# A change to a kernel

A Trainium2 kernel in Tile for eight cores. Each change is traced through the code before it is run; then its result is given, and at the end why.

## The inputs

From the reference program:

~~~python
kernel_name = 'mk_seq_postln_d1_jaxref_r8_65a276'
~~~

The reference program's inputs, by name, type and shape, before any split over the cores:

~~~text
L0_attn_hidden: bfloat16 [8, 256, 128]
L0_attn_W_in: bfloat16 [128, 1028]
L0_attn_dt_bias: bfloat16 [4]
L0_attn_A_log: bfloat16 [4]
L0_attn_norm_weight: bfloat16 [256]
L0_attn_W_out: bfloat16 [256, 128]
L0_ffn_shared_w1: bfloat16 [128, 512]
L0_ffn_shared_b1: bfloat16 [512]
L0_ffn_shared_w2: bfloat16 [512, 128]
L0_ffn_shared_b2: bfloat16 [128]
L0_ffn_router_w: bfloat16 [128, 8]
L0_ffn_router_b: bfloat16 [8]
L0_ffn_exp_w1: bfloat16 [8, 128, 512]
L0_ffn_exp_b1: bfloat16 [8, 512]
L0_ffn_exp_w2: bfloat16 [8, 512, 128]
L0_ffn_exp_b2: bfloat16 [8, 128]
~~~

## The kernel

This version passes the check below.

~~~python
import ml_dtypes
import numpy as np
from concourse import mybir
BF = mybir.dt.bfloat16
F32 = mybir.dt.float32
I32 = mybir.dt.int32
ACT = mybir.ActivationFunctionType
ALU = mybir.AluOpType
ENG = mybir.EngineType
PI = float(np.pi)
def input_shard_spec():
    return {"L0_attn_hidden": (("core_a", "core_b", "hbm"), None, None)}
def kernel(tc, ins, outs):
    nc = tc.nc
    out = outs[0]
    g = lambda n: ins[n]
    hid, W_in = g("L0_attn_hidden"), g("L0_attn_W_in")
    PE, ACTE, DVE, POOL, SP = nc.tensor, nc.scalar, nc.vector, nc.gpsimd, nc.sync
    u = np.arange(128)
    tri_np = (u[:, None] <= u[None, :]).astype(np.float32)
    mask_np = np.where(u[None, :] < u[:, None], -1e30, 0.0)
    hsel_np = (u[:, None] // 32 == np.arange(4)[None, :]).astype(np.float32)
    cb_np = np.concatenate([tri_np, np.ones((128, 128)), mask_np, hsel_np], axis=1)
    invf = (1.0 / 10000.0 ** (np.arange(32, dtype=np.float32) / 32)) / (2 * np.pi)
    cf_np = np.tile(invf, 4)[:, None].astype(np.float32).view(ml_dtypes.bfloat16)
    cb_d = nc.inline_tensor(np.concatenate([cb_np.astype(ml_dtypes.bfloat16), cf_np], axis=1), name="cb_const")
    with (
        tc.sbuf_pool(name="w", bufs=1) as wp,
        tc.sbuf_pool(name="a", bufs=1) as ap,
        tc.sbuf_pool(name="hs", bufs=4) as hsp,
        tc.psum_pool(name="ps", bufs=1) as ps,
        tc.manual_schedule(engines={ENG.Activation, ENG.DVE, ENG.PE, ENG.Pool, ENG.SP}),
    ):
        TT, TS, STT = DVE.tensor_tensor, DVE.tensor_scalar, DVE.scalar_tensor_tensor
        act, mm = ACTE.activation, PE.matmul
        def T(shape, dt, name):
            return ap.tile(shape, dt, name=name)
        def W(shape, name):
            return wp.tile(shape, BF, name=name)
        def P(shape, dt, name, tag):
            return ps.tile(shape, dt, name=name, tag=tag)
        x = W([128, 2, 128], "x")
        SP.dma_start(out=x[:], in_=hid[0].rearrange("(c p) d -> p c d", p=128))
        cb = W([128, 390], "cb")
        win = W([128, 516], "win")
        win2 = W([128, 512], "win2")
        ACTE.dma_start(out=win[:], in_=W_in[:, 512:1028])
        SP.dma_start(out=win2[:], in_=W_in[:, 0:512])
        SP.dma_start(out=cb[:], in_=cb_d[:, :])
        ACTE.preload_act_table_set("natural_log_exp_and_others")
        identb = W([128, 128], "identb")
        POOL.memset(identb[:], 1.0)
        POOL.affine_select(out=identb[:], in_=identb[:], pattern=[[-1, 128]], compare_op=ALU.is_equal, fill=0.0, base=0, channel_multiplier=1)
        dtb = W([1, 4], "dtb")
        POOL.dma_start(out=dtb[:], in_=g("L0_attn_dt_bias")[None, :])
        alog = W([128, 4], "alog")
        POOL.dma_start(out=alog[:], in_=g("L0_attn_A_log")[None, :].to_broadcast([128, 4]))
        consts = {}
        for nm, v in (("mhalf", -0.5), ("halfpi", PI / 2), ("eps6", 1e-6), ("eps5", 1e-5)):
            t = wp.tile([128, 1], F32, name=nm)
            POOL.memset(t[:], v)
            consts[nm] = t
        mhalf, halfpi, eps6, eps5 = (consts[k] for k in ("mhalf", "halfpi", "eps6", "eps5"))
        w1t = [W([128, 1, 512], "w1s"), W([128, 4, 512], "w1a"), W([128, 4, 512], "w1b")]
        wr = [W([128, 1, 512], "wrs"), W([128, 4, 512], "wra"), W([128, 4, 512], "wrb")]
        srcs = [g("L0_ffn_shared_w1")[None, :, :], g("L0_ffn_exp_w1")[0:4], g("L0_ffn_exp_w1")[4:8]]
        bsrc = [g("L0_ffn_shared_b1")[None, :], g("L0_ffn_exp_b1")[0:4], g("L0_ffn_exp_b1")[4:8]]
        w2t = [W([128, 1, 4, 128], "w2s"), W([128, 4, 4, 128], "w2a"), W([128, 4, 4, 128], "w2b")]
        w2src = [g("L0_ffn_shared_w2")[None, :, :], g("L0_ffn_exp_w2")[0:4], g("L0_ffn_exp_w2")[4:8]]
        wout = W([128, 2, 128], "wout")
        nw = W([128, 2], "nw")
        rwp = W([128, 8], "rwp")
        rwr = W([128, 8], "rwr")
        b2 = W([9, 128], "b2")
        def load_w1(k):
            n = srcs[k].shape[0]
            SP.dma_start(out=w1t[k][0:127], in_=srcs[k][:, 0:127, :].rearrange("e d f -> d e f"))
            SP.dma_start(out=wr[k][:], in_=srcs[k][:, 127, :][None, :, :].to_broadcast([128, n, 512]))
            SP.dma_start(out=w1t[k][127:128], in_=bsrc[k][None, :, :])
        load_w1(0)
        load_w1(1)
        SP.dma_start(out=wout[:], in_=g("L0_attn_W_out").rearrange("(c p) d -> p c d", p=128))
        SP.dma_start(out=nw[:], in_=g("L0_attn_norm_weight").rearrange("(c p) -> p c", p=128))
        SP.dma_start(out=rwp[0:127, :], in_=g("L0_ffn_router_w")[0:127, :])
        SP.dma_start(out=rwr[:], in_=g("L0_ffn_router_w")[127:128, :].to_broadcast([128, 8]))
        SP.dma_start(out=rwp[127:128, :], in_=g("L0_ffn_router_b")[None, :])
        SP.dma_start(out=w2t[0][:], in_=w2src[0].rearrange("e (p j) d -> p e j d", j=4))
        load_w1(2)
        for k in (1, 2):
            SP.dma_start(out=w2t[k][:], in_=w2src[k].rearrange("e (p j) d -> p e j d", j=4))
        SP.dma_start(out=b2[0:8, :], in_=g("L0_ffn_exp_b2")[:, :])
        SP.dma_start(out=b2[8:9, :], in_=g("L0_ffn_shared_b2")[None, :])
        def w1v(e):
            return w1t[0][:, 0, :] if e == 0 else w1t[1 + (e - 1) // 4][:, (e - 1) % 4, :]
        def w2v(e):
            return w2t[0][:, 0] if e == 0 else w2t[1 + (e - 1) // 4][:, (e - 1) % 4]
        def fold(e):
            k, i = (0, 0) if e == 0 else (1 + (e - 1) // 4, (e - 1) % 4)
            eng = DVE if e == 8 else POOL
            eng.tensor_tensor(out=w1t[k][0:127, i, :], in0=w1t[k][0:127, i, :], in1=wr[k][0:127, i, :], op=ALU.subtract)
        tri256, trib = cb[:, 0:256], cb[:, 0:128]
        onesb, maskb, hsel = cb[:, 128:256], cb[:, 256:384], cb[:, 384:388]
        cf = cb[:, 388:390].bitcast(F32)
        ones_row = W([1, 128], "ones_row")
        DVE.memset(ones_row[:], 1.0)
        xT = T([128, 258], BF, "xT")
        DVE.memset(xT[:, 256:258], 0.0)
        x1T = [T([128, 128], BF, f"x1T_{c}") for c in range(2)]
        for c in range(2):
            DVE.memset(x1T[c][96:128, :], 1.0)
        xt_ps = P([128, 256], BF, "xt_ps", "b0")
        for c in range(2):
            PE.transpose(xt_ps[:, c * 128:(c + 1) * 128], x[:, c, :], identb[:])
        DVE.tensor_copy(out=xT[:, 0:256], in_=xt_ps[:])
        dt_ps = P([128, 2, 2, 4], F32, "dt_ps", "b1")
        for sh in range(2):
            for c in range(2):
                mm(dt_ps[:, sh, c, :], lhsT=xT[:, sh + c * 128: sh + c * 128 + 128], rhs=win[:, 512:516],
                   start=(sh == 0 and c == 0), stop=False, skip_group_check=True)
        mm(dt_ps[:], lhsT=ones_row[:], rhs=dtb[0:1, None, None, :].to_broadcast([1, 2, 2, 4]), start=False, stop=True, skip_group_check=True)
        pb = P([128, 2, 256], F32, "pb", "b3")
        pc = P([128, 2, 256], F32, "pc", "b4")
        px = P([128, 2, 256], F32, "px", "b5")
        pz = P([128, 2, 256], F32, "pz", "b6")
        for eo in range(2):
            mm(pb[:, eo, :], lhsT=win[:, eo:256:2], rhs=xT[:, 0:256], start=True, stop=True)
        for eo in range(2):
            mm(pc[:, eo, :], lhsT=win[:, 256 + eo:512:2], rhs=xT[:, 0:256], start=True, stop=True)
        for c in range(2):
            mm(pz[:, c, :], lhsT=win2[:, c * 128:(c + 1) * 128], rhs=xT[:, 0:256], start=True, stop=True)
        vm = T([128, 2, 2, 4], F32, "vm")
        TS(out=vm[:], in0=dt_ps[:], scalar1=40.0, scalar2=None, op0=ALU.min)
        ee = T([128, 2, 2, 4], F32, "ee")
        act(ee[:], vm[:], ACT.Exp)
        ll = T([128, 2, 2, 4], F32, "ll")
        act(ll[:], ee[:], ACT.Ln, bias=1.0)
        eA = T([128, 4], F32, "eA")
        act(eA[:], alog[:], ACT.Exp)
        ACTE.preload_act_table_set("silu_and_others")
        dth = T([128, 2, 4], BF, "dth")
        TT(out=dth[:], in0=dt_ps[:, 0], in1=ll[:, 0], op=ALU.max)
        dt = T([128, 2, 2, 4], F32, "dt")
        TT(out=dt[:], in0=dt_ps[:], in1=ll[:], op=ALU.max)
        dtl = T([128, 2, 4], BF, "dtl")
        TT(out=dtl[:], in0=dt[:, 0], in1=dth[:], op=ALU.subtract)
        eAb = eA[:, None, :].to_broadcast([128, 2, 4])
        dta = T([128, 2, 4], BF, "dta")
        STT(out=dta[:], in0=dt[:, 0], scalar=-1.0, in1=eAb, op0=ALU.mult, op1=ALU.mult)
        ndta = T([128, 2, 4], BF, "ndta")
        TT(out=ndta[:], in0=dt[:, 0], in1=eAb, op=ALU.mult)
        cum = [P([128, 128], F32, f"cum{c}", ["b2", "b0"][c]) for c in range(2)]
        for c in range(2):
            steps = [(t, b) for t in (dth, dtl) for b in range(c + 1)]
            for n, (t, b) in enumerate(steps):
                for h in range(4):
                    mm(cum[c][32 * h:32 * h + 32, :], lhsT=t[:, b, h:h + 1].to_broadcast([128, 32]), rhs=(trib if b == c else onesb),
                       start=(n == 0), stop=(n == len(steps) - 1), skip_group_check=True, tile_position=(0, 32 * h))
        bc = T([128, 2, 4, 128], BF, "bc")
        DVE.tensor_copy(out=bc[:, :, 0:2, :].rearrange("p c e t -> p e c t"), in_=pb[:].rearrange("p e (c t) -> p e c t", c=2))
        act(bc[:, :, 2:4, :].rearrange("p c e t -> p e c t"), pc[:].rearrange("p e (c t) -> p e c t", c=2), ACT.Copy)
        sz = T([128, 2, 256], BF, "sz")
        act(sz[:], pz[:], ACT.Silu)
        sn = [T([128, 128], BF, f"sn{c}") for c in range(2)]
        cs = [T([128, 128], BF, f"cs{c}") for c in range(2)]
        S2PI = 2 * PI * (1 - 2.0 ** -22)
        ki = [T([128, 128], I32, f"ki{c}") for c in range(2)]
        fr = [T([128, 128], F32, f"fr{c}") for c in range(2)]
        fa = [T([128, 128], F32, f"fa{c}") for c in range(2)]
        for c in range(2):
            TS(out=ki[c][:], in0=cum[c][:], scalar1=cf, scalar2=None, op0=ALU.mult)
        for c in range(2):
            STT(out=fr[c][:], in0=cum[c][:], scalar=cf, in1=ki[c][:], op0=ALU.mult, op1=ALU.subtract)
            act(sn[c][:], fr[c][:], ACT.Sin, scale=S2PI)
            STT(out=fa[c][:], in0=fr[c][:], scalar=-1.0, in1=fr[c][:], op0=ALU.mult, op1=ALU.max)
            act(cs[c][:], fa[c][:], ACT.Sin, scale=-S2PI, bias=halfpi[:, 0:1])
        ACTE.preload_act_table_set("natural_log_exp_and_others")
        for c in range(2):
            mm(px[:, c, :], lhsT=xT[:, c * 128:(c + 1) * 128], rhs=win2[:, 256:512], start=True, stop=True)
        D = T([128, 3, 4, 128], BF, "D")
        q_ps = P([128, 2, 4], F32, "q_ps", "b2")
        prod = T([128, 2, 2, 128], BF, "prod")
        def decay(k, tag):
            sb, tb = ((0, 0), (0, 1), (1, 1))[k]
            da = P([128, 4, 128], F32, f"da{k}", tag)
            steps = [(trib, ndta[:, sb, :, None].to_broadcast([128, 4, 128]))]
            if sb == tb:
                steps.append((identb[:], maskb[:, None, :].to_broadcast([128, 4, 128])))
            else:
                steps.append((onesb, dta[:, sb, :, None].to_broadcast([128, 4, 128])))
            for n, (l, r) in enumerate(steps):
                mm(da[:], lhsT=l, rhs=r, start=(n == 0), stop=False, skip_group_check=True)
            for h in range(4):
                mm(da[:, h, :], lhsT=dta[:, tb, h:h + 1].to_broadcast([128, 128]), rhs=trib, start=False, stop=(h == 3), skip_group_check=True)
            return da
        def rope_products(c):
            p1 = T([128, 4, 128], BF, f"p1_{c}")
            p2 = T([128, 4, 128], BF, f"p2_{c}")
            TT(out=p2[:], in0=bc[:, c], in1=sn[c][:, None, :].to_broadcast([128, 4, 128]), op=ALU.mult)
            TT(out=p1[:], in0=bc[:, c], in1=cs[c][:, None, :].to_broadcast([128, 4, 128]), op=ALU.mult)
            return p1, p2
        er = T([128, 2, 2, 128], BF, "er")
        orr = T([128, 2, 2, 128], BF, "orr")
        def rope_sums(c, p1, p2):
            TT(out=er[:, c], in0=p1[:, 0::2, :], in1=p2[:, 1::2, :], op=ALU.subtract)
            TT(out=orr[:, c], in0=p2[:, 0::2, :], in1=p1[:, 1::2, :], op=ALU.add)
        def qprod():
            for c in range(2):
                POOL.tensor_tensor(out=prod[:, c], in0=bc[:, c, 0:2, :], in1=bc[:, c, 2:4, :], op=ALU.mult)
            for c in range(2):
                for eo in range(2):
                    mm(q_ps[:, c, :], lhsT=prod[:, c, eo, :], rhs=hsel, start=(c == 0 and eo == 0), stop=(eo == 1), skip_group_check=True)
        whh = T([128, 2, 4], F32, "whh")
        gq = T([128, 2, 4], F32, "gq")
        xw = T([128, 2, 4, 64], BF, "xw")
        xg = T([128, 2, 4, 64], BF, "xg")
        def weigh(c, dst, wt):
            TT(out=dst[:, c], in0=px[:, c, :].rearrange("p (h q) -> p h q", h=4), in1=wt[:, c, :, None].to_broadcast([128, 4, 64]), op=ALU.mult)
        da0 = decay(0, "b7")
        qprod()
        da1 = decay(1, "b0")
        POOL.tensor_tensor(out=whh[:], in0=dt[:, 0], in1=dt[:, 1], op=ALU.add)
        POOL.tensor_scalar(out=whh[:], in0=whh[:], scalar1=0.5, scalar2=None, op0=ALU.mult)
        pA = rope_products(0)
        rope_sums(0, *pA)
        STT(out=gq[:], in0=q_ps[:], scalar=-0.5, in1=dt[:, 1], op0=ALU.mult, op1=ALU.mult)
        pB = rope_products(1)
        M = T([128, 3, 4, 128], BF, "M")
        s = [P([128, 3, 128], F32, f"s{h}", ["b3", "b4", "b6", "b1"][h]) for h in range(4)]
        def scores(sb, t0, t1, col):
            for k, t in enumerate((er, orr)):
                for h in range(4):
                    rs = slice(32 * h, 32 * h + 32)
                    mm(s[h][:, col:col + t1 - t0, :], lhsT=t[rs, sb, 0, :], rhs=t[rs, t0:t1, 1, :], start=(k == 0), stop=(k == 1), skip_group_check=True, tile_position=(32 * h, 0))
        fold(0)
        fold(1)
        scores(0, 0, 1, 0)
        weigh(0, xw, whh)
        weigh(0, xg, gq)
        act(D[:, 0], da0[:], ACT.Exp)
        act(D[:, 1], da1[:], ACT.Exp)
        yT = [P([128, 2, 128], F32, f"yT{c}", ["b7", "b5"][c]) for c in range(2)]
        def y_first(c):
            for pr in range(2):
                mm(yT[c][:, pr, :], lhsT=xg[:, c, 2 * pr:2 * pr + 2, :], rhs=identb[:], start=(pr == 0), stop=False, skip_group_check=True)
        def y_add(c, blk, sb, h, stop):
            po = slice(64 * (h % 2), 64 * (h % 2) + 64)
            mm(yT[c][po, h // 2, :], lhsT=xw[:, sb, h, :], rhs=M[:, blk, h, :], start=False, stop=stop, skip_group_check=True)
        da2 = decay(2, "b2")
        act(D[:, 2], da2[:], ACT.Exp)
        y_first(0)
        for h in range(4):
            TT(out=M[:, 0, h, :], in0=s[h][:, 0, :], in1=D[:, 0, h, :], op=ALU.mult)
        for h in range(4):
            y_add(0, 0, 0, h, True)
        nwf = wp.tile([128, 2], F32, name="nwf")
        POOL.tensor_copy(out=nwf[:], in_=nw[:])
        wo = W([128, 2, 128], "wo")
        for k in range(2):
            act(wo[:, k, :], wout[:, k, :], ACT.Copy, scale=nwf[:, k:k + 1])
        fold(2)
        MB = lambda h: TT(out=M[:, 1:3, h, :], in0=s[h][:, 1:3, :], in1=D[:, 1:3, h, :], op=ALU.mult)
        yg = [T([128, 2, 128], BF, f"yg{c}") for c in range(2)]
        sq = [T([128, 2, 128], BF, f"sq{c}") for c in range(2)]
        o_ps = [P([128, 128], F32, f"o{c}", ["b0", "b5"][c]) for c in range(2)]
        ss_ps = [P([128, 1], F32, f"ss{c}", ["b2", "b0"][c]) for c in range(2)]
        small = lambda nm: T([128, 1], F32, nm)
        r1 = [T([128, 128], F32, f"r1{c}") for c in range(2)]
        x1b = [T([128, 128], BF, f"x1b{c}") for c in range(2)]
        def gate(c):
            TT(out=yg[c][:], in0=yT[c][:], in1=sz[:, :, c * 128:(c + 1) * 128], op=ALU.mult)
        def oproj(c):
            for k in range(2):
                mm(o_ps[c][:], lhsT=yg[c][:, k, :], rhs=wo[:, k, :], start=(k == 0), stop=(k == 1))
            for k in range(2):
                mm(ss_ps[c][:], lhsT=sq[c][:, k, :], rhs=onesb[:, 0:1], start=(k == 0), stop=(k == 1))
        def rsqrt_act(src, scale, eps, nm):
            l, r = small("l" + nm), small("r" + nm)
            act(l[:], src, ACT.Ln, scale=scale, bias=eps[:, 0:1])
            act(r[:], l[:], ACT.Exp, scale=-0.5)
            return r
        def rsqrt_pool(src, scale, eps, nm):
            l, r = small("l" + nm), small("r" + nm)
            TS(out=l[:], in0=src, scalar1=scale, scalar2=eps, op0=ALU.mult, op1=ALU.add)
            POOL.tensor_tensor(out=r[:], in0=l[:], in1=mhalf[:], op=ALU.pow)
            return r
        def stats(src, nm):
            st, mv = T([128, 6], F32, f"st{nm}"), T([128, 2], F32, f"mv{nm}")
            DVE.bn_stats(out=st[:], in_=src)
            DVE.bn_aggr(out=mv[:], in_=st[:])
            return mv
        def norm(out_, src, mv, r):
            TS(out=out_, in0=src, scalar1=mv[:, 0:1], scalar2=r[:, 0:1], op0=ALU.subtract, op1=ALU.mult)
        def resid(c, r):
            STT(out=r1[c][:], in0=o_ps[c][:], scalar=r[:, 0:1], in1=x[:, c], op0=ALU.mult, op1=ALU.add)
        def tr(c, tag):
            xp = P([128, 128], BF, f"x1t{c}", tag)
            PE.transpose(xp[:], x1b[c][:], identb[:])
            DVE.tensor_copy(out=x1T[c][0:127, :], in_=xp[0:127, :])
        TT(out=er[:, 1], in0=pB[0][:, 0::2, :], in1=pB[1][:, 1::2, :], op=ALU.subtract)
        gate(0)
        act(sq[0][:], yg[0][:], ACT.Square)
        TT(out=orr[:, 1], in0=pB[1][:, 0::2, :], in1=pB[0][:, 1::2, :], op=ALU.add)
        oproj(0)
        scores(0, 1, 2, 1)
        scores(1, 1, 2, 2)
        rr = rsqrt_act(ss_ps[0][:], 1.0 / 256, eps6, "ra")
        weigh(1, xw, whh)
        resid(0, rr)
        mv = stats(r1[0][:], "a")
        rr = rsqrt_act(mv[:, 1:2], 1.0, eps5, "la")
        ACTE.preload_act_table_set("gelu_and_others")
        MB(0)
        norm(x1b[0][:], r1[0][:], mv, rr)
        MB(1)
        tr(0, "b2")
        weigh(1, xg, gq)
        MB(2)
        MB(3)
        fold(3)
        POOL.tensor_tensor(out=rwp[0:127, :], in0=rwp[0:127, :], in1=rwr[0:127, :], op=ALU.subtract)
        for e in (4, 5, 6, 7):
            fold(e)
        acc = [T([128, 128], F32, f"acc{c}") for c in range(2)]
        every = [wp.tile([64, 8, 256], BF, name=f"every{c}") for c in range(2)]
        items = [(c, e) for c in range(2) for e in range(9)]
        hts = {}
        cbn, cbb = {}, {}
        ybank = {}
        def ffn1(i):
            c, e = items[i]
            hp = P([128, 4, 128], F32, f"h_{c}_{e}", ["b3", "b4", "b6"][i % 3])
            for j in range(4):
                mm(hp[:, j, :], lhsT=w1v(e)[:, j::4], rhs=x1T[c][:], start=True, stop=True)
            ht = hsp.tile([128, 4, 128], BF, name=f"ht_{c}_{e}", tag="ht")
            act(ht[:], hp[:], ACT.Gelu)
            hts[i] = ht
        def ffn2(i):
            c, e = items[i]
            if i % 2 == 0:
                ybank[0] = P([128, 2, 128], F32, f"y_{i}", ["b7", "b2", "b1"][(i // 2) % 3])
            yp = ybank[0][:, i % 2, :]
            ht = hts.pop(i)
            for j in range(4):
                mm(yp, lhsT=ht[:, j, :], rhs=w2v(e)[:, j, :], start=(j == 0), stop=(j == 3))
            def add():
                if e == 0:
                    TT(out=acc[c][:], in0=yp, in1=x1b[c][:], op=ALU.add)
                else:
                    STT(out=acc[c][:], in0=yp, scalar=cbn[c][:, e - 1:e], in1=acc[c][:], op0=ALU.mult, op1=ALU.add)
            return add
        def router1(c):
            lg = P([128, 8], F32, f"lg{c}", "b0")
            mm(lg[:], lhsT=x1T[c][:], rhs=rwp[:], start=True, stop=True)
            mx = T([128, 8], F32, f"mx{c}")
            DVE.max(out=mx[:], in_=lg[:])
            df = T([128, 8], F32, f"df{c}")
            TS(out=df[:], in0=lg[:], scalar1=mx[:, 0:1], scalar2=None, op0=ALU.subtract)
            th = T([128, 8], F32, f"th{c}")
            act(th[:], df[:], ACT.Tanh, scale=0.5)
            return lg, mx, th
        def router2(c, lg, mx, th):
            om = T([128, 8], F32, f"om{c}")
            TS(out=om[:], in0=th[:], scalar1=-1.0, scalar2=1.0, op0=ALU.mult, op1=ALU.add)
            DVE.reciprocal(out=om[:], in_=om[:])
            zz, se, dn, rc = small(f"zz{c}"), small(f"se{c}"), small(f"dn{c}"), small(f"rc{c}")
            ex = T([128, 8], F32, f"ex{c}")
            STT(out=ex[:], in0=th[:], scalar=1.0, in1=om[:], op0=ALU.add, op1=ALU.mult, accum_out=zz[:])
            em = T([128, 8], F32, f"em{c}")
            STT(out=em[:], in0=lg[:], scalar=mx[:, 1:2], in1=ex[:], op0=ALU.is_ge, op1=ALU.mult, accum_out=se[:])
            STT(out=dn[:], in0=zz[:], scalar=1e-9, in1=se[:], op0=ALU.mult, op1=ALU.add)
            DVE.reciprocal(out=rc[:], in_=dn[:])
            cn = T([128, 8], F32, f"cn{c}")
            TS(out=cn[:], in0=em[:], scalar1=rc[:, 0:1], scalar2=None, op0=ALU.mult)
            cx = T([128, 9], BF, f"cx{c}")
            POOL.memset(cx[:, 8:9], 1.0)
            DVE.tensor_copy(out=cx[:, 0:8], in_=cn[:])
            cbn[c], cbb[c] = cn, cx
        ct = [T([9, 128], BF, f"ct{c}") for c in range(2)]
        def bias2a(c):
            ctp = P([9, 128], BF, f"ctp{c}", "b0")
            PE.transpose(ctp[:], cbb[c][:], identb[:])
            DVE.tensor_copy(out=ct[c][:], in_=ctp[:])
        def bias2b(c):
            by = P([128, 128], F32, f"by{c}", "b0")
            mm(by[:], lhsT=ct[c][:], rhs=b2[:], start=True, stop=True)
            TT(out=acc[c][:], in0=by[:], in1=acc[c][:], op=ALU.add)
        mine = [T([128, 128], BF, f"mine{c}") for c in range(2)]
        def send(c):
            with tc.collective(replica_groups=[list(range(8))], shared_outs=[every[c][:]], sems=1) as col:
                (recv,) = col.sems
                col.remote_dma_broadcast_einops(every[c][:], mine[c][:], remote_sem=recv, repeat="R (a b) f -> S a R (b f)", sizes={"b": 2})
                col.wait_inc(recv, 16, acquire=[every[c][:]])
            SP.dma_start(out=out[:, c * 128:(c + 1) * 128, :].rearrange("r (a b) d -> a r (b d)", b=2), in_=every[c][:])
        adds = {}
        st = {}
        def step(i):
            if i + 2 < len(items):
                ffn1(i + 2)
            adds[i] = ffn2(i)
        ffn1(0)
        ffn1(1)
        mk_th = router1(0)
        y_first(1)
        for h in range(4):
            y_add(1, 1, 0, h, False)
            y_add(1, 2, 1, h, True)
        step(0)
        gate(1)
        router2(0, *mk_th)
        step(1)
        act(sq[1][:], yg[1][:], ACT.Square)
        fold(8)
        adds[0]()
        step(2)
        oproj(1)
        rr = rsqrt_pool(ss_ps[1][:], 1.0 / 256, 1e-6, "rb")
        adds[1]()
        step(3)
        adds[2]()
        resid(1, rr)
        mv = stats(r1[1][:], "b")
        rr = rsqrt_pool(mv[:, 1:2], 1.0, 1e-5, "lb")
        adds[3]()
        step(4)
        step(5)
        norm(x1b[1][:], r1[1][:], mv, rr)
        tr(1, "b5")
        adds[4]()
        adds[5]()
        step(6)
        bias2a(0)
        step(7)
        bias2b(0)
        adds[6]()
        adds[7]()
        step(8)
        mk_th = router1(1)
        step(9)
        adds[8]()
        mv = stats(acc[0][:], "fa")
        rr = rsqrt_pool(mv[:, 1:2], 1.0, 1e-5, "fa")
        router2(1, *mk_th)
        adds[9]()
        step(10)
        step(11)
        norm(mine[0][:], acc[0][:], mv, rr)
        send(0)
        adds[10]()
        adds[11]()
        step(12)
        bias2a(1)
        step(13)
        bias2b(1)
        adds[12]()
        adds[13]()
        step(14)
        step(15)
        adds[14]()
        adds[15]()
        ACTE.preload_act_table_set("natural_log_exp_and_others")
        step(16)
        adds[16]()
        step(17)
        adds[17]()
        mv = stats(acc[1][:], "fb")
        rr = rsqrt_act(mv[:, 1:2], 1.0, eps5, "fb")
        norm(mine[1][:], acc[1][:], mv, rr)
        send(1)
~~~

## The check

Each version is built for the chip and then run in the instruction-level simulator with its race detector on. The run must end, and the outputs must be finite and agree with the reference within bounds. A version can fail by a data race, a semaphore race, a deadlock, NaN or inf, wrong values, a read of memory that it has not written, or a refusal by the build. The simulator fills memory that was never written with NaN and refuses most reads of bytes that still belong to an earlier tile. Tile gives a tile its slot at its first write; tiles of one tag take their slots in the order in which the code first writes them, while other ready work may be reordered; a deadlock over slots is found when the kernel is built.

## Change 1, to the kernel above

~~~diff
--- before.py
+++ after.py
@@ -108,10 +108,21 @@
         x1T = [T([128, 128], BF, f"x1T_{c}") for c in range(2)]
         for c in range(2):
             DVE.memset(x1T[c][96:128, :], 1.0)
+        mvx, mx2 = [], []
+        def xstats(c):
+            st = T([128, 6], F32, f"stx{c}")
+            DVE.bn_stats(out=st[:], in_=x[:, c, :])
+            mv = T([128, 2], F32, f"mvx{c}")
+            DVE.bn_aggr(out=mv[:], in_=st[:])
+            m2 = T([128, 1], F32, f"mx2{c}")
+            TS(out=m2[:], in0=mv[:, 0:1], scalar1=2.0, scalar2=None, op0=ALU.mult)
+            mvx.append(mv)
+            mx2.append(m2)
         xt_ps = P([128, 256], BF, "xt_ps", "b0")
         for c in range(2):
             PE.transpose(xt_ps[:, c * 128:(c + 1) * 128], x[:, c, :], identb[:])
         DVE.tensor_copy(out=xT[:, 0:256], in_=xt_ps[:])
+        xstats(0)
         dt_ps = P([128, 2, 2, 4], F32, "dt_ps", "b1")
         for sh in range(2):
             for c in range(2):
@@ -216,6 +227,7 @@
         def weigh(c, dst, wt):
             TT(out=dst[:, c], in0=px[:, c, :].rearrange("p (h q) -> p h q", h=4), in1=wt[:, c, :, None].to_broadcast([128, 4, 64]), op=ALU.mult)
         da0 = decay(0, "b7")
+        fold(0)
         qprod()
         da1 = decay(1, "b0")
         POOL.tensor_tensor(out=whh[:], in0=dt[:, 0], in1=dt[:, 1], op=ALU.add)
@@ -231,7 +243,6 @@
                 for h in range(4):
                     rs = slice(32 * h, 32 * h + 32)
                     mm(s[h][:, col:col + t1 - t0, :], lhsT=t[rs, sb, 0, :], rhs=t[rs, t0:t1, 1, :], start=(k == 0), stop=(k == 1), skip_group_check=True, tile_position=(32 * h, 0))
-        fold(0)
         fold(1)
         scores(0, 0, 1, 0)
         weigh(0, xw, whh)
@@ -262,7 +273,7 @@
         yg = [T([128, 2, 128], BF, f"yg{c}") for c in range(2)]
         sq = [T([128, 2, 128], BF, f"sq{c}") for c in range(2)]
         o_ps = [P([128, 128], F32, f"o{c}", ["b0", "b5"][c]) for c in range(2)]
-        ss_ps = [P([128, 1], F32, f"ss{c}", ["b2", "b0"][c]) for c in range(2)]
+        ss_ps = [P([128, 1], F32, f"ss{c}", ["b2", "b1"][c]) for c in range(2)]
         small = lambda nm: T([128, 1], F32, nm)
         r1 = [T([128, 128], F32, f"r1{c}") for c in range(2)]
         x1b = [T([128, 128], BF, f"x1b{c}") for c in range(2)]
@@ -271,6 +282,7 @@
         def oproj(c):
             for k in range(2):
                 mm(o_ps[c][:], lhsT=yg[c][:, k, :], rhs=wo[:, k, :], start=(k == 0), stop=(k == 1))
+        def sumsq(c):
             for k in range(2):
                 mm(ss_ps[c][:], lhsT=sq[c][:, k, :], rhs=onesb[:, 0:1], start=(k == 0), stop=(k == 1))
         def rsqrt_act(src, scale, eps, nm):
@@ -290,35 +302,62 @@
             return mv
         def norm(out_, src, mv, r):
             TS(out=out_, in0=src, scalar1=mv[:, 0:1], scalar2=r[:, 0:1], op0=ALU.subtract, op1=ALU.mult)
-        def resid(c, r):
+        def ostats(c):
+            mvo = stats(o_ps[c][:], f"o{c}")
+            junk = T([128, 128], BF, f"junk{c}")
+            sxo = small(f"sxo{c}")
+            STT(out=junk[:], in0=o_ps[c][:], scalar=2.0 / 128, in1=x[:, c, :], op0=ALU.mult, op1=ALU.mult, accum_out=sxo[:])
+            nc2 = small(f"nc2{c}")
+            STT(out=nc2[:], in0=mvo[:, 0:1], scalar=mx2[c][:, 0:1], in1=sxo[:], op0=ALU.mult, op1=ALU.subtract)
+            return mvo, nc2
+        def varsum(c, r, mvo, nc2):
+            t1, var = small(f"t1{c}"), small(f"var{c}")
+            STT(out=t1[:], in0=mvo[:, 1:2], scalar=r[:, 0:1], in1=nc2[:], op0=ALU.mult, op1=ALU.subtract)
+            STT(out=var[:], in0=t1[:], scalar=r[:, 0:1], in1=mvx[c][:, 1:2], op0=ALU.mult, op1=ALU.add)
+            return var
+        def resid(c, r, mvo):
             STT(out=r1[c][:], in0=o_ps[c][:], scalar=r[:, 0:1], in1=x[:, c], op0=ALU.mult, op1=ALU.add)
+            m = small(f"m1{c}")
+            STT(out=m[:], in0=mvo[:, 0:1], scalar=r[:, 0:1], in1=mvx[c][:, 0:1], op0=ALU.mult, op1=ALU.add)
+            return m
+        fill_n = [0]
+        def fill(n, tag):
+            f = P([128, 512], F32, f"fill{fill_n[0]}", tag)
+            fill_n[0] += 1
+            for _ in range(n):
+                mm(f[:], lhsT=identb[:], rhs=win2[:], start=True, stop=True)
         def tr(c, tag):
             xp = P([128, 128], BF, f"x1t{c}", tag)
             PE.transpose(xp[:], x1b[c][:], identb[:])
             DVE.tensor_copy(out=x1T[c][0:127, :], in_=xp[0:127, :])
+        fill(2, "b2")
         TT(out=er[:, 1], in0=pB[0][:, 0::2, :], in1=pB[1][:, 1::2, :], op=ALU.subtract)
         gate(0)
         act(sq[0][:], yg[0][:], ACT.Square)
         TT(out=orr[:, 1], in0=pB[1][:, 0::2, :], in1=pB[0][:, 1::2, :], op=ALU.add)
         oproj(0)
         scores(0, 1, 2, 1)
+        sumsq(0)
         scores(1, 1, 2, 2)
         rr = rsqrt_act(ss_ps[0][:], 1.0 / 256, eps6, "ra")
+        mvo = ostats(0)
         weigh(1, xw, whh)
-        resid(0, rr)
-        mv = stats(r1[0][:], "a")
-        rr = rsqrt_act(mv[:, 1:2], 1.0, eps5, "la")
+        var = varsum(0, rr, *mvo)
+        m1 = resid(0, rr, mvo[0])
+        rr = rsqrt_act(var[:], 1.0, eps5, "la")
         ACTE.preload_act_table_set("gelu_and_others")
+        fill(6, "b2")
         MB(0)
-        norm(x1b[0][:], r1[0][:], mv, rr)
+        TS(out=x1b[0][:], in0=r1[0][:], scalar1=m1[:, 0:1], scalar2=rr[:, 0:1], op0=ALU.subtract, op1=ALU.mult)
         MB(1)
         tr(0, "b2")
         weigh(1, xg, gq)
         MB(2)
         MB(3)
         fold(3)
+        fold(4)
         POOL.tensor_tensor(out=rwp[0:127, :], in0=rwp[0:127, :], in1=rwr[0:127, :], op=ALU.subtract)
-        for e in (4, 5, 6, 7):
+        for e in (5, 6, 7):
             fold(e)
         acc = [T([128, 128], F32, f"acc{c}") for c in range(2)]
         every = [wp.tile([64, 8, 256], BF, name=f"every{c}") for c in range(2)]
@@ -336,7 +375,9 @@
             hts[i] = ht
         def ffn2(i):
             c, e = items[i]
-            if i % 2 == 0:
+            if i == 17:
+                ybank[0] = P([128, 2, 128], F32, f"y_{i}", "b5")
+            elif i % 2 == 0:
                 ybank[0] = P([128, 2, 128], F32, f"y_{i}", ["b7", "b2", "b1"][(i // 2) % 3])
             yp = ybank[0][:, i % 2, :]
             ht = hts.pop(i)
@@ -360,21 +401,28 @@
             return lg, mx, th
         def router2(c, lg, mx, th):
             om = T([128, 8], F32, f"om{c}")
-            TS(out=om[:], in0=th[:], scalar1=-1.0, scalar2=1.0, op0=ALU.mult, op1=ALU.add)
-            DVE.reciprocal(out=om[:], in_=om[:])
             zz, se, dn, rc = small(f"zz{c}"), small(f"se{c}"), small(f"dn{c}"), small(f"rc{c}")
             ex = T([128, 8], F32, f"ex{c}")
+            em = T([128, 8], F32, f"em{c}")
+            cn = T([128, 8], F32, f"cn{c}")
+            cx = T([128, 9], BF, f"cx{c}")
+            cbn[c], cbb[c] = cn, cx
+            POOL.memset(cx[:, 8:9], 1.0)
+            TS(out=om[:], in0=th[:], scalar1=-1.0, scalar2=1.0, op0=ALU.mult, op1=ALU.add)
+            yield
+            DVE.reciprocal(out=om[:], in_=om[:])
+            yield
             STT(out=ex[:], in0=th[:], scalar=1.0, in1=om[:], op0=ALU.add, op1=ALU.mult, accum_out=zz[:])
-            em = T([128, 8], F32, f"em{c}")
+            yield
             STT(out=em[:], in0=lg[:], scalar=mx[:, 1:2], in1=ex[:], op0=ALU.is_ge, op1=ALU.mult, accum_out=se[:])
+            yield
             STT(out=dn[:], in0=zz[:], scalar=1e-9, in1=se[:], op0=ALU.mult, op1=ALU.add)
+            yield
             DVE.reciprocal(out=rc[:], in_=dn[:])
-            cn = T([128, 8], F32, f"cn{c}")
+            yield
             TS(out=cn[:], in0=em[:], scalar1=rc[:, 0:1], scalar2=None, op0=ALU.mult)
-            cx = T([128, 9], BF, f"cx{c}")
-            POOL.memset(cx[:, 8:9], 1.0)
-            DVE.tensor_copy(out=cx[:, 0:8], in_=cn[:])
-            cbn[c], cbb[c] = cn, cx
+            TS(out=cx[:, 0:8], in0=em[:], scalar1=rc[:, 0:1], scalar2=None, op0=ALU.mult)
+            yield
         ct = [T([9, 128], BF, f"ct{c}") for c in range(2)]
         def bias2a(c):
             ctp = P([9, 128], BF, f"ctp{c}", "b0")
@@ -399,68 +447,82 @@
             adds[i] = ffn2(i)
         ffn1(0)
         ffn1(1)
-        mk_th = router1(0)
+        lmt = router1(0)
+        r2 = router2(0, *lmt)
         y_first(1)
         for h in range(4):
             y_add(1, 1, 0, h, False)
             y_add(1, 2, 1, h, True)
+        gate(1)
+        TT(out=sq[1][:], in0=yg[1][:], in1=yg[1][:], op=ALU.mult)
         step(0)
-        gate(1)
-        router2(0, *mk_th)
+        oproj(1)
+        sumsq(1)
+        xstats(1)
+        next(r2)
+        rr = rsqrt_pool(ss_ps[1][:], 1.0 / 256, 1e-6, "rb")
+        next(r2)
+        mvo = ostats(1)
+        next(r2)
         step(1)
-        act(sq[1][:], yg[1][:], ACT.Square)
+        next(r2)
+        next(r2)
+        next(r2)
+        var = varsum(1, rr, *mvo)
+        next(r2)
+        rr2 = rsqrt_pool(var[:], 1.0, 1e-5, "lb")
+        m1 = resid(1, rr, mvo[0])
+        adds[0]()
+        adds[1]()
+        step(2)
+        TS(out=x1b[1][:], in0=r1[1][:], scalar1=m1[:, 0:1], scalar2=rr2[:, 0:1], op0=ALU.subtract, op1=ALU.mult)
+        step(3)
+        step(4)
+        tr(1, "b5")
         fold(8)
-        adds[0]()
-        step(2)
-        oproj(1)
-        rr = rsqrt_pool(ss_ps[1][:], 1.0 / 256, 1e-6, "rb")
-        adds[1]()
-        step(3)
         adds[2]()
-        resid(1, rr)
-        mv = stats(r1[1][:], "b")
-        rr = rsqrt_pool(mv[:, 1:2], 1.0, 1e-5, "lb")
         adds[3]()
-        step(4)
         step(5)
-        norm(x1b[1][:], r1[1][:], mv, rr)
-        tr(1, "b5")
+        lmt = router1(1)
+        r2 = router2(1, *lmt)
         adds[4]()
+        next(r2)
+        step(6)
+        next(r2)
         adds[5]()
-        step(6)
+        next(r2)
+        next(r2)
         bias2a(0)
         step(7)
         bias2b(0)
+        next(r2)
         adds[6]()
+        next(r2)
         adds[7]()
+        next(r2)
         step(8)
-        mk_th = router1(1)
         step(9)
         adds[8]()
         mv = stats(acc[0][:], "fa")
+        adds[9]()
         rr = rsqrt_pool(mv[:, 1:2], 1.0, 1e-5, "fa")
-        router2(1, *mk_th)
-        adds[9]()
         step(10)
+        bias2a(1)
         step(11)
+        bias2b(1)
+        adds[10]()
         norm(mine[0][:], acc[0][:], mv, rr)
         send(0)
-        adds[10]()
         adds[11]()
-        step(12)
-        bias2a(1)
-        step(13)
-        bias2b(1)
-        adds[12]()
-        adds[13]()
-        step(14)
-        step(15)
-        adds[14]()
-        adds[15]()
+        for i in (12, 14):
+            step(i)
+            step(i + 1)
+            adds[i]()
+            adds[i + 1]()
         ACTE.preload_act_table_set("natural_log_exp_and_others")
         step(16)
+        step(17)
         adds[16]()
-        step(17)
         adds[17]()
         mv = stats(acc[1][:], "fb")
         rr = rsqrt_act(mv[:, 1:2], 1.0, eps5, "fb")
~~~

### Trace

**Step 1. Hunks in order.**
- `xstats(c)`: new SBUF tiles `stx`, `mvx`, `mx2`; DVE reads `x`. `xstats(0)` runs after the `xT` copy.
- `fold(0)` moves ahead of `qprod()` on Pool.
- `ss1` moves from tag b0 to b1.
- `oproj` is split; `sumsq(c)` holds the `ss_ps` matmuls.
- `ostats`, `varsum` and a new `resid` give mean and variance algebraically.
- `fill(n, tag)`: `[128, 512]` F32 in b2, once with 2 and once with 6 matmuls.
- Chunk 0's tail uses `var`, `m1`; `fold(4)` moves.
- `ffn2(17)` takes a bank of its own, tag b5.
- `router2` becomes a generator.
- The main sequence is reordered: `gate(1)`, the `sq[1]` square on DVE, `router1(1)`, the adds and the bias steps.

**Step 2. xstats.** `x` is written by the first SP DMA, and the PE transposes already read it. `bn_stats` takes 128 bf16 columns into F32 `[128, 6]`; `bn_aggr` gives mean and variance. `T` and `TS` exist before the definition. `mvx[0]` and `mx2[0]` are appended by `xstats(0)`, before `ostats(0)`. Index 1 comes from `xstats(1)`, which precedes `ostats(1)` and `varsum(1, ...)`. The names `mx20`, `mx21` do not clash with the router's `mx0`, `mx1`; `stx0` and `mvx0` are also unused elsewhere.

**Step 3. fold(0), fold(4).** Does Pool stall in a cycle? `fold(0)` needs only the `load_w1(0)` DMAs, issued by SP with no wait on compute. `qprod` then follows. `ffn1(0)` comes later in the code, so the fold precedes the read. `fold(4)` through `fold(7)` still stand before any `ffn1`.

**Step 4. Variance algebra.** `sxo` accumulates `o * 2/128 * x`, twice the mean product. `nc2 = mean_o * 2 mean_x - sxo`, which is -2 cov. `t1 = var_o * r - nc2 = r var_o + 2 cov`. `var = t1 * r + var_x`, exactly the variance of `x + r o`. `m = mean_o * r + mean_x`. The final `(r1 - m1) * rr` matches the old `norm`. The accumulation is a sum along the free dimension, as the router's `zz` needs it. Each STT has at most one PSUM tensor (`o_ps`), which meets the VectorE limit of one PSUM tensor input that the Trainium skill gives on its PSUM page. `sxo` is F32, though `junk` is bf16; no accumulator is narrow.

**Step 5. Tag b2.** First writes: `cum0`, `q_ps`, `da2`, `fill0`, `ss0`, `fill1`, `x1t0`, `y_2`, `y_8`, `y_14`. `fill0` needs `act(D[:, 2], da2[:], ACT.Exp)`, traced earlier. `ss0` needs only the PE fill matmuls to end. `fill1` needs the Ln read of `ss0`, which precedes it on ACT and depends on `sumsq(0)`, before it on PE. `x1t0` follows `fill1`. A fill tile has no reader; its accessors are its own matmuls. Its size is 2048 bytes, one bank, with N = 512; `identb` and `win2` are both written. The fills cannot reach an output.

**Step 6. Tag b1.** Order: `dt_ps`, `s3`, `ss1`, `y_4`, `y_10`, `y_16`. `ss1` is written in `sumsq(1)`; the last reader of `s3` is `MB(3)`, issued on DVE much earlier. Its own reader is the DVE `TS` in `rsqrt_pool`, before `step(4)` writes `y_4`.

**Step 7. Tag b0.** Order: `xt_ps`, `cum1`, `da1`, `o0`, `lg0`, `lg1`, `ctp0`, `by0`, `ctp1`, `by1`. `o0` is last read by `ostats(0)` and `resid(0)`, before `router1(0)`. `lg0` is last read by `em`, the fourth `next`, just after `step(1)`. `lg1` comes after `step(5)`. Could `ctp0` wait for a reader of `lg1` that stands behind it? Before `bias2a(0)` there are four `next(r2)` calls; the fourth emits `em`, the last read of `lg1`. That closes it by exactly one call. `by0` is read in `bias2b(0)`, before `ctp1` at `bias2a(1)`.

**Step 8. Tag b5.** Order: `px`, `yT1`, `o1`, `x1t1`, `y_17`. `gate(1)` reads `yT1` before `oproj(1)`. `ostats(1)` and `resid(1)` read `o1` before `tr(1, "b5")`. The copy out of `x1t1` precedes `step(17)`. `yp = ybank[0][:, 1, :]` lies inside `[128, 2, 128]`, and the unwritten half is not read.

**Step 9. y banks.** `y_0` (b7) serves items 0 and 1; `adds[0]` and `adds[1]` come before `step(2)`, and b7 returns at `step(6)`. `y_2`'s adds come before `step(5)`, b2 returns at `step(8)`. `y_4`'s adds 4 and 5 precede `step(10)`. `y_6`'s 6 and 7 precede `step(12)`; `y_8`'s 8 and 9 precede `step(14)`. `y_10`'s 10 and 11 precede `step(16)`. In each case the adds stand before the reuse in code order. `adds[0]` may overlap a later same-bank PE write only if Tile left it unordered, but both are in one tile, and it follows `step(1)` as well.

**Step 10. Generators.** There are seven yields. The first generator gets three `next` calls, then three after `step(1)`, then one after `varsum`: seven, so `cn` and `cx` are emitted before `adds[1]()`. The second gets 1, 1, 2, then 1, 1, 1: seven, ending before `step(8)`. `cbn[c]` and `cbb[c]` are set in the first `next`, before use. `cx[:, 8:9]` is set by Pool; columns 0 to 7 by the last DVE `TS`; `bias2a(0)` and `bias2a(1)` come later.

**Step 11. Order of values.** `fold(8)` stands before `step(5)`; `ffn1(8)` is called in `step(6)`. `x1T[1]` is copied in `tr(1)`, before `router1(1)` and before `ffn1(9)` in `step(7)`. `adds[9]` initialises `acc[1]` before `bias2b(1)` adds to it. `bias2b(0)` and `adds[8]` precede the `fa` stats. Neither `mv` nor `rr` is rebound before `norm(mine[0]...)`. On chunk 1, `rr` and `rr2` are kept apart.

**Step 12. Engine cycles.** DVE's `x1b[1]` waits on `rr2`, a Pool pow fed by an earlier DVE `TS`. On Pool only folds, `cx` memset and the `rb` pow stand ahead, each fed by earlier work. PE's `tr(1)` waits on that, with steps 3 and 4 ahead of it; the DVE adds they could wait for are already ahead. Before `oproj(1)` PE has `step(0)`, whose banks b6 and b7 were freed by `MB(2)` and `gate(0)`. The four `ht` slots cover the lookahead of two. ACT's Tanh for chunk 1 waits on DVE `df`, which waits on `lg1` from PE, with no later ACT work needed.

**Step 13. Communication.** `send` is unchanged; `send(0)` follows the write of `mine[0]`, and each chunk has its own `every` tile and semaphore.

**Step 14. Weighing.** No fault followed. The riskiest new access is `lg1` sharing b0 ahead of `ctp0`; the fourth `next(r2)` before `bias2a(0)` closes it. What remains is a builder check on the unread fills or on `bn_stats` of bf16, about which the Trainium skill does not say. The forecast is a pass.

Verdict before the run: it passes the check (chance of passing: 87 in 100).

### Result

The version passed the check.

## Why change 1 passed

A near version deadlocked:

~~~text
concourse.bass_interp.DeadlockException: Deadlock detected!
Tile ss1_366 (needed by I-502, InstMatmult from kernel.py::287) is waiting for a slot of tag 'b0' of pool 'ps' (bufs=1); all of that tag's slots are held by lg0_468.
If the tiles on a line above must be live at the same time, raise bufs= for their tag or give some of them another tag.
Core 0, ins I-503, InstMatmult from kernel.py::287 deadlocked waiting for instruction I-502, InstMatmult from kernel.py::287 to start in instruction I-503
Core 0, ins I-523, InstTensorScalarPtr from kernel.py::295 deadlocked waiting for instruction I-503, InstMatmult from kernel.py::287 to complete in instruction I-523
[cut]
~~~

From that version to this one:

~~~diff
--- before.py
+++ after.py
@@ -274,5 +274,5 @@
         sq = [T([128, 2, 128], BF, f"sq{c}") for c in range(2)]
         o_ps = [P([128, 128], F32, f"o{c}", ["b0", "b5"][c]) for c in range(2)]
-        ss_ps = [P([128, 1], F32, f"ss{c}", ["b2", "b0"][c]) for c in range(2)]
+        ss_ps = [P([128, 1], F32, f"ss{c}", ["b2", "b1"][c]) for c in range(2)]
         small = lambda nm: T([128, 1], F32, nm)
         r1 = [T([128, 128], F32, f"r1{c}") for c in range(2)]
@@ -492,6 +492,6 @@
         adds[5]()
         next(r2)
+        next(r2)
         bias2a(0)
-        next(r2)
         step(7)
         bias2b(0)
~~~

The change could most easily have broken at bank b0, which holds one slot. `lg0` keeps it until its last reader, `em`, on the fourth `next(r2)`, after `step(1)`. The `TS` of `rsqrt_pool(ss_ps[1][:], ...)` stands earlier on DVE.

In the near version `ss1` also had tag b0. The message says `ss1_366` waits for the slot held by `lg0_468`, and I-523, an InstTensorScalarPtr, waits for the matmul I-503; by the line numbers in the diffs, line 287 is the matmul in `sumsq` and line 295 the `TS` in `rsqrt_pool`, so I-523 is that `TS`. The printed part of the message stops there, and the code gives the rest: `em` is behind I-523 in DVE order, so `lg0` is never released.

`["b2", "b1"][c]` removes the cycle. In b1 the tile before `ss1` is `s3`, last read by `MB(3)`, already issued; the next is `y_4`, first written in `step(4)`, after the `TS`.

The other hunk guards the same bank. `ctp0` follows `lg1` in b0. With three calls before `bias2a(0)`, `em` would stand behind the copy out of `ctp0`, a second cycle (not run alone). The fourth `next(r2)` puts `em` ahead.

That `ss1` waits for the slot that `lg0` holds comes from the message; that a slot is freed only after the last access to its tile is Tile's rule; the order comes from the code.

On a chip. No chip run of this version is shown, and a pass in the simulator leaves that open.

The trace in hindsight. The forecast was right. Steps 6 and 7 decide it: step 6 frees `ss1` from b0's traffic, and step 7 finds that the fourth `next(r2)` before `bias2a(0)` is needed "by exactly one call". Recounted: seven yields, `em` on the fourth call, both generators driven seven times, and the bank orders for b0, b1, b2 and b5 hold. Step 6 did not say what `lg0` would have done to `ss1` in b0, which is the near version's failure.

Step 12 is false in "only folds, `cx` memset and the `rb` pow stand ahead": the `rwp` subtract also stands there on Pool, between `fold(4)` and `fold(5)`. It needs only DMA loads. Earlier on Pool stand also the set-up work, the `qprod` products, the two `whh` instructions and the `nwf` copy, which wait only on loads or on work issued before them, so the conclusion stands.

The result settles step 14's doubt about unread fills and bf16 `bn_stats` for the build and simulator only.

To carry over. When a reordering splits a routine across other work and its PSUM tiles share a one-slot tag, list that tag's tiles in first-write order and check that each tile's last reader is issued ahead of any instruction that waits, directly or through another engine, for the next tile.
